# DLRM tower: interaction products two samples per matmul, with 32-wide sample slots, four Gram banks, a per-quadrant flip and single-buffered lookup banks

A Trainium2 kernel in raw Bass, reviewed for correctness before it was run.

## The reference

~~~python
import numpy as np
import jax
import jax.numpy as jnp
def _softmax(x, axis=-1):
    return jax.nn.softmax(x, axis=axis)
def _gelu(x):
    return jax.nn.gelu(x, approximate=True)
def _silu(x):
    return jax.nn.silu(x)
def _sigmoid(x):
    return jax.nn.sigmoid(x)
def _layernorm(x, axis=-1, eps=1e-05):
    m = jnp.mean(x, axis=axis, keepdims=True)
    v = jnp.var(x, axis=axis, keepdims=True)
    return (x - m) / jnp.sqrt(v + eps)
def _scatter_add(tgt, idx, src, axis=0):
    return tgt.at[idx].add(src)
def _segment_sum(src, seg, n):
    return jax.ops.segment_sum(src, seg, n)
kernel_name = 'mk_dlrm_tower_d1_rec_r8_282c28'
def setup_inputs(seed: int=0):
    np.random.seed(seed)
    _w = jnp.asarray
    def _rec_inputs():
        import jax
        import jax.numpy as jnp
        _tk = jax.random.key(seed)
        ids = jnp.stack([jax.random.randint(jax.random.fold_in(_tk, 200 + f), (2048,), 0, v, jnp.int32) for f, v in enumerate([1250, 1250, 125000, 1000, 1000, 1000, 12500, 1250, 1000, 1250, 1000, 1000, 1250, 12500, 1250, 12500, 1000, 1250, 1000, 1250, 12500, 1000, 1000, 12500, 1250, 12500])], axis=1)
        tbl_0 = 0.05 * jax.random.normal(jax.random.fold_in(_tk, 500 + 0), (1250, 128), jnp.float32)
        tbl_1 = 0.05 * jax.random.normal(jax.random.fold_in(_tk, 500 + 1), (1250, 128), jnp.float32)
        tbl_2 = 0.05 * jax.random.normal(jax.random.fold_in(_tk, 500 + 2), (125000, 128), jnp.float32)
        tbl_3 = 0.05 * jax.random.normal(jax.random.fold_in(_tk, 500 + 3), (1000, 128), jnp.float32)
        tbl_4 = 0.05 * jax.random.normal(jax.random.fold_in(_tk, 500 + 4), (1000, 128), jnp.float32)
        tbl_5 = 0.05 * jax.random.normal(jax.random.fold_in(_tk, 500 + 5), (1000, 128), jnp.float32)
        tbl_6 = 0.05 * jax.random.normal(jax.random.fold_in(_tk, 500 + 6), (12500, 128), jnp.float32)
        tbl_7 = 0.05 * jax.random.normal(jax.random.fold_in(_tk, 500 + 7), (1250, 128), jnp.float32)
        tbl_8 = 0.05 * jax.random.normal(jax.random.fold_in(_tk, 500 + 8), (1000, 128), jnp.float32)
        tbl_9 = 0.05 * jax.random.normal(jax.random.fold_in(_tk, 500 + 9), (1250, 128), jnp.float32)
        tbl_10 = 0.05 * jax.random.normal(jax.random.fold_in(_tk, 500 + 10), (1000, 128), jnp.float32)
        tbl_11 = 0.05 * jax.random.normal(jax.random.fold_in(_tk, 500 + 11), (1000, 128), jnp.float32)
        tbl_12 = 0.05 * jax.random.normal(jax.random.fold_in(_tk, 500 + 12), (1250, 128), jnp.float32)
        tbl_13 = 0.05 * jax.random.normal(jax.random.fold_in(_tk, 500 + 13), (12500, 128), jnp.float32)
        tbl_14 = 0.05 * jax.random.normal(jax.random.fold_in(_tk, 500 + 14), (1250, 128), jnp.float32)
        tbl_15 = 0.05 * jax.random.normal(jax.random.fold_in(_tk, 500 + 15), (12500, 128), jnp.float32)
        tbl_16 = 0.05 * jax.random.normal(jax.random.fold_in(_tk, 500 + 16), (1000, 128), jnp.float32)
        tbl_17 = 0.05 * jax.random.normal(jax.random.fold_in(_tk, 500 + 17), (1250, 128), jnp.float32)
        tbl_18 = 0.05 * jax.random.normal(jax.random.fold_in(_tk, 500 + 18), (1000, 128), jnp.float32)
        tbl_19 = 0.05 * jax.random.normal(jax.random.fold_in(_tk, 500 + 19), (1250, 128), jnp.float32)
        tbl_20 = 0.05 * jax.random.normal(jax.random.fold_in(_tk, 500 + 20), (12500, 128), jnp.float32)
        tbl_21 = 0.05 * jax.random.normal(jax.random.fold_in(_tk, 500 + 21), (1000, 128), jnp.float32)
        tbl_22 = 0.05 * jax.random.normal(jax.random.fold_in(_tk, 500 + 22), (1000, 128), jnp.float32)
        tbl_23 = 0.05 * jax.random.normal(jax.random.fold_in(_tk, 500 + 23), (12500, 128), jnp.float32)
        tbl_24 = 0.05 * jax.random.normal(jax.random.fold_in(_tk, 500 + 24), (1250, 128), jnp.float32)
        tbl_25 = 0.05 * jax.random.normal(jax.random.fold_in(_tk, 500 + 25), (12500, 128), jnp.float32)
        _rk = jax.random.fold_in(_tk, 7)
        r_dense_features = -0.000292821 + 1.00034 * jax.random.normal(jax.random.fold_in(_rk, 101), (2048, 128), jnp.float32)
        W_top1 = 0.0405887 * jax.random.normal(jax.random.fold_in(_tk, 801), (607, 512), jnp.float32)
        W_top2 = 0.0441942 * jax.random.normal(jax.random.fold_in(_tk, 802), (512, 256), jnp.float32)
        W_top3 = 0.0625 * jax.random.normal(jax.random.fold_in(_tk, 803), (256, 1), jnp.float32)
        b_top1 = jnp.zeros((512,), jnp.float32)
        b_top2 = jnp.zeros((256,), jnp.float32)
        return (r_dense_features, ids, tbl_0, tbl_1, tbl_2, tbl_3, tbl_4, tbl_5, tbl_6, tbl_7, tbl_8, tbl_9, tbl_10, tbl_11, tbl_12, tbl_13, tbl_14, tbl_15, tbl_16, tbl_17, tbl_18, tbl_19, tbl_20, tbl_21, tbl_22, tbl_23, tbl_24, tbl_25, W_top1, b_top1, W_top2, b_top2, W_top3)
    r_dense_features, ids, tbl_0, tbl_1, tbl_2, tbl_3, tbl_4, tbl_5, tbl_6, tbl_7, tbl_8, tbl_9, tbl_10, tbl_11, tbl_12, tbl_13, tbl_14, tbl_15, tbl_16, tbl_17, tbl_18, tbl_19, tbl_20, tbl_21, tbl_22, tbl_23, tbl_24, tbl_25, W_top1, b_top1, W_top2, b_top2, W_top3 = _rec_inputs()
    def _L0_rec_setup():
        import jax, jax.numpy as jnp
        import numpy as np
        F = 26
        _TRIU_I, _TRIU_J = np.triu_indices(F + 1, k=1)
        key = jax.random.key(seed)
        k1, k2 = jax.random.split(key)
        B, D = (4096, 128)
        dense_features = jax.random.normal(k1, (B, D), dtype=jnp.float32)
        sparse_features = jax.random.normal(k2, (B, F, D), dtype=jnp.float32)
        return {'dense_features': dense_features, 'sparse_features': sparse_features}
    _L0_rec_all = _L0_rec_setup()
    _L0_rec_in = {k: v for k, v in _L0_rec_all.items() if k in ()}
    del _L0_rec_all
    return {'r_dense_features': r_dense_features, 'ids': ids, 'tbl_0': tbl_0, 'tbl_1': tbl_1, 'tbl_2': tbl_2, 'tbl_3': tbl_3, 'tbl_4': tbl_4, 'tbl_5': tbl_5, 'tbl_6': tbl_6, 'tbl_7': tbl_7, 'tbl_8': tbl_8, 'tbl_9': tbl_9, 'tbl_10': tbl_10, 'tbl_11': tbl_11, 'tbl_12': tbl_12, 'tbl_13': tbl_13, 'tbl_14': tbl_14, 'tbl_15': tbl_15, 'tbl_16': tbl_16, 'tbl_17': tbl_17, 'tbl_18': tbl_18, 'tbl_19': tbl_19, 'tbl_20': tbl_20, 'tbl_21': tbl_21, 'tbl_22': tbl_22, 'tbl_23': tbl_23, 'tbl_24': tbl_24, 'tbl_25': tbl_25, 'W_top1': W_top1, 'b_top1': b_top1, 'W_top2': W_top2, 'b_top2': b_top2, 'W_top3': W_top3}
def reference(r_dense_features, ids, tbl_0, tbl_1, tbl_2, tbl_3, tbl_4, tbl_5, tbl_6, tbl_7, tbl_8, tbl_9, tbl_10, tbl_11, tbl_12, tbl_13, tbl_14, tbl_15, tbl_16, tbl_17, tbl_18, tbl_19, tbl_20, tbl_21, tbl_22, tbl_23, tbl_24, tbl_25, W_top1, b_top1, W_top2, b_top2, W_top3):
    import jax
    import jax.numpy as jnp
    def _L0_rec_ref(dense_features, sparse_features):
        import jax, jax.numpy as jnp
        import numpy as np
        F = 26
        _TRIU_I, _TRIU_J = np.triu_indices(F + 1, k=1)
        combined = jnp.concatenate([dense_features[:, None, :], sparse_features], axis=1)
        interactions = jnp.einsum('bfd,bgd->bfg', combined, combined)
        interactions_flat = interactions[:, _TRIU_I, _TRIU_J]
        return jnp.concatenate([dense_features, interactions_flat], axis=1)
    e = jnp.stack([tbl_0[ids[:, 0]], tbl_1[ids[:, 1]], tbl_2[ids[:, 2]], tbl_3[ids[:, 3]], tbl_4[ids[:, 4]], tbl_5[ids[:, 5]], tbl_6[ids[:, 6]], tbl_7[ids[:, 7]], tbl_8[ids[:, 8]], tbl_9[ids[:, 9]], tbl_10[ids[:, 10]], tbl_11[ids[:, 11]], tbl_12[ids[:, 12]], tbl_13[ids[:, 13]], tbl_14[ids[:, 14]], tbl_15[ids[:, 15]], tbl_16[ids[:, 16]], tbl_17[ids[:, 17]], tbl_18[ids[:, 18]], tbl_19[ids[:, 19]], tbl_20[ids[:, 20]], tbl_21[ids[:, 21]], tbl_22[ids[:, 22]], tbl_23[ids[:, 23]], tbl_24[ids[:, 24]], tbl_25[ids[:, 25]]], axis=1)
    z = _L0_rec_ref(r_dense_features, e)
    z = z.reshape(z.shape[0], -1)
    h = jnp.concatenate([z, r_dense_features], axis=1)
    h = jnp.maximum(h @ W_top1 + b_top1, 0.0)
    h = jnp.maximum(h @ W_top2 + b_top2, 0.0)
    y = h @ W_top3
    return y
_drawn_inputs = setup_inputs
def setup_inputs(seed=0):
    import zlib
    import numpy as np
    out = dict(_drawn_inputs(seed))
    spreads = {'b_top1': (0.0, 0.1), 'b_top2': (0.0, 0.1)}
    factors = {}
    for name, (base, spread) in spreads.items():
        noise = np.random.default_rng([zlib.crc32(name.encode()), seed]).standard_normal(out[name].shape)
        drawn = base * np.exp(spread * noise) if base else spread * noise
        out[name] = jnp.asarray(drawn.astype(out[name].dtype))
    for name, factor in factors.items():
        out[name] = (out[name] * factor).astype(out[name].dtype)
    return out
~~~

## The kernel before

This version passed the check below.

~~~python
from contextlib import ExitStack
import numpy as np
import concourse.bass as bass
from concourse import mybir
F32 = mybir.dt.float32
F16 = mybir.dt.float16
BF16 = mybir.dt.bfloat16
I16 = mybir.dt.int16
I32 = mybir.dt.int32
ALU = mybir.AluOpType
ACT = mybir.ActivationFunctionType
B, D, NF = 2048, 128, 27
NE = NF - 1
P = 128
TILES = B // P
SLOTS = 32
NJ = NF - 1
Q, G = 4, P // 4
N1, N2 = 512, 256
VOCAB = [1250, 1250, 125000, 1000, 1000, 1000, 12500, 1250, 1000, 1250, 1000, 1000, 1250, 12500, 1250,
         12500, 1000, 1250, 1000, 1250, 12500, 1000, 1000, 12500, 1250, 12500]
VS = 1000
VC = 8
VPAD = VC * P
NHOT = 8
PER_GROUP = 4
LOOKED = [f for f, v in enumerate(VOCAB) if v == VS][:NHOT]
FETCHED = [f for f in range(NE) if f not in LOOKED]
NFETCH = len(FETCHED)
SLOT_FEATURE = [0] + [f + 1 for f in FETCHED] + [f + 1 for f in LOOKED]
NFIRST = 8
def groups_of(t):
    slots = list(range(1, 1 + NFETCH))
    groups = [slots[a:a + PER_GROUP] for a in range(0, NFETCH, PER_GROUP)]
    if t < 2:
        extra = list(range(1 + NFETCH + NFIRST, NF))
        groups += [extra[a:a + PER_GROUP] for a in range(0, len(extra), PER_GROUP)]
    return groups
GROUPS = [(t, slots) for t in range(TILES) for slots in groups_of(t)]
FIRST = [[t for t, _ in GROUPS].index(t) for t in range(TILES)] + [len(GROUPS)]
PLACES = 14
ROWS_AT = [16 * sum(len(s) for _, s in GROUPS[i % PLACES:i + 1:PLACES]) for i in range(len(GROUPS))]
PER_PAIR = [NFIRST] + [NHOT] * (TILES // 2 - 1)
LOOK_AT = [sum(PER_PAIR[:k]) for k in range(TILES // 2 + 1)]
RING = 4
XT = 4
WIDE = 2 * P
HALVES = 2
ROW = P * NF + SLOTS - NF
BG = G // HALVES
RECTS = []
_at = 0
for _s in range(0, NJ, 3):
    _c = min(3, NJ - _s)
    RECTS.append((_s, _c, min(_s + 3, NJ), _at))
    _at += _c * RECTS[-1][2]
PAIRS = _at
KP = -(-PAIRS // P)
K1, K2 = KP + 1, N1 // P
M1, M2 = N1 // P, N2 // P
LOADS = 7
BATCHES = [(t, t + 1) for t in range(0, TILES - 2, 2)] + [(TILES - 2,), (TILES - 1,)]
PARTS = [(0, 1), (2, 3)]
def pair_rows():
    rows = np.full(KP * P, -1, np.int64)
    for s, c, r, off in RECTS:
        for a in range(c):
            for i in range(r):
                j = s + a + 1
                if i < j:
                    x, y = sorted((SLOT_FEATURE[i], SLOT_FEATURE[j]))
                    rows[off + a * r + i] = D + x * NF - x * (x + 1) // 2 + y - x - 1
    return rows
def build(nc, dense_t, ids, ids_hot, tables, hot_tables, w1p, w1a, w1b, b1, w2, b2, w3, out):
    with ExitStack() as ctx:
        def sb(name, shape, dt=F32):
            return ctx.enter_context(nc.sbuf_tensor(name, shape, dt))
        def sem(name):
            return ctx.enter_context(nc.semaphore(name))
        ident = sb("ident", [P, P])
        ids_sb = sb("ids_sb", [P, TILES, NE], I32)
        ids_16 = sb("ids_16", [P, 2, NHOT, WIDE], I16)
        row_of = sb("row_of", [P, VC])
        emb = sb("emb", [P, PLACES, PER_GROUP, D])
        parts = sb("parts", [P, NHOT, 3, VC, D], BF16)
        onehot = sb("onehot", [P, RING, VC, WIDE], BF16)
        xt = sb("xt", [P, XT, ROW])
        stage = emb[:, PLACES - 4:PLACES, :, :].rearrange("p (k c) f d -> p k (c f) d", k=2)
        late = sb("late", [P, NJ * SLOTS + KP * WIDE + M2 * WIDE])
        rest = late[:, 0:2 * VC * D].rearrange("p (k c d) -> p k c d", k=2, c=VC)
        turned = late[:, 0:NJ * SLOTS].rearrange("p (j g) -> p j g", j=NJ)
        pairs_t = late[:, NJ * SLOTS:NJ * SLOTS + KP * WIDE].rearrange("p (c s) -> p c s", c=KP)
        h2 = late[:, NJ * SLOTS + KP * WIDE:].rearrange("p (m s) -> p m s", m=M2)
        dense_sb = sb("dense_sb", [P, B])
        pairs = sb("pairs", [P, 2, KP * P])
        h1 = sb("h1", [P, M1, WIDE])
        y_sb = sb("y_sb", [1, 2, WIDE])
        w1_sb = sb("w1_sb", [P, K1, N1])
        w1b_sb = sb("w1b_sb", [P, N1])
        w2_sb = sb("w2_sb", [P, K2, N2])
        w3_sb = sb("w3_sb", [P, M2])
        b1_sb = sb("b1_sb", [P, M1])
        b2_sb = sb("b2_sb", [P, M2])
        p_fetch = ctx.enter_context(nc.psum_tensor("p_fetch", [P, 2, PER_GROUP, P], F32))
        p_hot = ctx.enter_context(nc.psum_tensor("p_hot", [P, 2, 512], F32))
        pgram = ctx.enter_context(nc.psum_tensor("pgram", [P, HALVES, 512], F32))
        pmix = ctx.enter_context(nc.psum_tensor("pmix", [P, 512], F32))
        ph1 = ctx.enter_context(nc.psum_tensor("ph1", [P, 512], F32))
        ppairs = pmix[:, 0:KP * P].rearrange("p (k s) -> p k s", k=KP)
        s_zero = sem("s_zero")
        s_ident = sem("s_ident")
        s_row_of = sem("s_row_of")
        s_pads = sem("s_pads")
        s_ids = [sem("s_ids_first"), sem("s_ids_rest")]
        s_ids_hot = [sem(f"s_ids_hot{k}") for k in range(2)]
        s_dense = sem("s_dense")
        s_weights = sem("s_weights")
        s_w1 = sem("s_w1")
        s_stage = [sem(f"s_stage{k}") for k in range(2)]
        s_part = [sem(f"s_part{k}") for k in range(3)]
        s_rest = sem("s_rest")
        s_hot = sem("s_hot")
        s_looked = sem("s_looked")
        s_rows = [sem(f"s_rows{k}") for k in range(PLACES)]
        s_turned = sem("s_turned")
        s_x_fetch = sem("s_x_fetch")
        s_x_hot = sem("s_x_hot")
        s_x_dense = sem("s_x_dense")
        s_gram = sem("s_gram")
        s_flip = sem("s_flip")
        s_pick = [sem("s_pick_dve"), sem("s_pick_act")]
        s_pp = sem("s_pp")
        s_pe = sem("s_pe")
        s_l1 = sem("s_l1")
        s_r1 = sem("s_r1")
        s_l2 = sem("s_l2")
        s_r2 = sem("s_r2")
        s_l3 = sem("s_l3")
        s_y = sem("s_y")
        s_out = [sem("s_out0"), sem("s_out1")]
        block = ctx.enter_context(nc.Block())
        def wait(eng, s, value):
            if value > 0:
                eng.wait_ge(s, value)
        def features(t, first, n):
            rows = xt[:, t % XT, 0:P * NF].rearrange("p (g q f) -> p q g f", q=Q, f=NF)
            return rows[:, :, :, first:first + n]
        def pairs_bank(t):
            return ppairs if t < TILES - 1 else p_fetch[:, len(GROUPS) % 2, 0:KP, :]
        last_ph1 = [p_hot[:, 1, 0:P], p_fetch[:, (len(GROUPS) - 1) % 2, 0, :], p_hot[:, 0, 0:P], ph1[:, 0:P]]
        last_ph2 = [pgram[:, m, 0:P] for m in range(M2)]
        def layer1_bank(b, part):
            return p_hot[:, 0, :] if part == 1 and b == len(BATCHES) - 2 else ph1
        def width(b):
            return P * len(BATCHES[b])
        @block.sync
        def _(sp):
            def load_ids_hot(k):
                if k >= 2:
                    sp.wait_ge(s_hot, LOOK_AT[k - 1])
                sp.dma_start(ids_16[:, k % 2, :, :].rearrange("p n s -> p (n s)"),
                             ids_hot[k:k + 1, :].partition_broadcast(P)).then_inc(s_ids_hot[k % 2], 16)
            def load_table(n):
                if n >= 2:
                    sp.wait_ge(s_rest, n - 1)
                sp.dma_start(stage[:, n % 2, :, :],
                             hot_tables[n].rearrange("(p c) d -> p c d", c=VC)).then_inc(s_stage[n % 2], 16)
            def store(b):
                sp.wait_ge(s_y, b + 1)
                first = P * BATCHES[b][0]
                sp.dma_start(out[first:first + width(b), :].rearrange("s o -> o s"),
                             y_sb[:, b % 2, 0:width(b)]).then_inc(s_out[b % 2], 16)
            sp.dma_start(ids_sb[:, 0, :], ids[:, 0, :]).then_inc(s_ids[0], 16)
            load_table(0)
            load_ids_hot(0)
            sp.dma_start(ids_sb[:, 1:TILES, :], ids[:, 1:TILES, :]).then_inc(s_ids[1], 16)
            load_table(1)
            load_table(2)
            sp.dma_start(dense_sb[:], dense_t).then_inc(s_dense, 16)
            load_table(3)
            load_ids_hot(1)
            for n in range(4, NHOT):
                load_table(n)
            loads = [(w1_sb[:, 0:KP, :], w1p.rearrange("(c p) n -> p c n", p=P)),
                     (w1_sb[:, KP, :], w1a), (w1b_sb[:], w1b),
                     (w2_sb[:], w2.rearrange("(c p) n -> p c n", p=P)),
                     (w3_sb[:], w3), (b1_sb[:], b1), (b2_sb[:], b2)]
            assert len(loads) == LOADS
            for dst, src in loads:
                sp.dma_start(dst, src).then_inc(s_weights, 16)
            for k in range(2, TILES // 2):
                load_ids_hot(k)
                if k >= 4:
                    store(k - 4)
            for b in range(TILES // 2 - 4, len(BATCHES)):
                store(b)
            for k in range(2):
                sp.wait_ge(s_out[k], 16 * len(BATCHES[k::2]))
        @block.gpsimd
        def _(pool):
            pool.memset(ident[:], 0.0).then_inc(s_zero, 1)
            pool.iota(row_of[:], pattern=[[1, VC]], base=0, channel_multiplier=VC,
                      allow_small_or_imprecise_dtypes=True).then_inc(s_row_of, 1)
            pool.wait_ge(s_zero, 1)
            pool.affine_select(out=ident[:], in_=ident[:], compare_op=ALU.not_equal, fill=1.0, base=0,
                               pattern=[[-1, P]], channel_multiplier=1).then_inc(s_ident, 1)
            def gather(i):
                t, slots = GROUPS[i]
                if i >= PLACES:
                    pool.wait_ge(s_turned, i - PLACES + 1)
                if i == PLACES - 4:
                    pool.wait_ge(s_rest, NHOT)
                for n, slot in enumerate(slots):
                    f = SLOT_FEATURE[slot] - 1
                    pool.indirect_dma_start(
                        out=emb[:, i % PLACES, n, :], out_offset=None, in_=tables[f],
                        in_offset=bass.IndirectOffsetOnAxis(ap=ids_sb[:, t, f:f + 1], axis=0),
                    ).then_inc(s_rows[i % PLACES], 16)
            pool.wait_ge(s_ids[0], 16)
            for i in range(FIRST[1]):
                gather(i)
            pool.wait_ge(s_ids[1], 16)
            for i in range(FIRST[1], len(GROUPS)):
                gather(i)
        @block.tensor
        def _(pe):
            def turn(t, g):
                i = FIRST[t] + g
                pe.wait_ge(s_rows[i % PLACES], ROWS_AT[i])
                wait(pe, s_x_fetch, i - 1)
                for n in range(len(GROUPS[i][1])):
                    last = pe.transpose(p_fetch[:, i % 2, n, :], emb[:, i % PLACES, n, :], ident[:])
                last.then_inc(s_turned, 1)
            def look(k, table):
                at = LOOK_AT[k] + table
                wait(pe, s_x_hot, at - 1)
                pe.wait_ge(s_hot, at + 1)
                if k < 2:
                    pe.wait_ge(s_part[2], table + 1)
                for part in range(3):
                    for v in range(VC):
                        last = pe.matmul(p_hot[:, at % 2, 0:WIDE], parts[:, table, part, v, :], onehot[:, at % RING, v, :],
                                         start=(part == 0 and v == 0), stop=(part == 2 and v == VC - 1))
                last.then_inc(s_looked, 1)
            def gram(t, half):
                if half == 0:
                    pe.wait_ge(s_x_fetch, FIRST[t + 1])
                    pe.wait_ge(s_x_hot, LOOK_AT[t // 2 + 1])
                    pe.wait_ge(s_x_dense, t + 1)
                wait(pe, s_flip, HALVES * (t - 1) + half + 1)
                for c in range(BG):
                    for q in range(Q):
                        first = ((half * BG + c) * Q + q) * NF
                        last = pe.matmul(pgram[SLOTS * q:SLOTS * q + SLOTS, half, c * NJ:c * NJ + NJ],
                                         xt[:, t % XT, first:first + SLOTS], xt[:, t % XT, first + 1:first + NF],
                                         start=True, stop=True)
                last.then_inc(s_gram, 1)
            def turn_pairs(t, b):
                for s in s_pick:
                    pe.wait_ge(s, t + 1)
                wait(pe, s_pe, t)
                if t < TILES - 1:
                    wait(pe, s_y, b)
                else:
                    pe.wait_ge(s_x_fetch, len(GROUPS))
                for c in range(KP):
                    last = pe.transpose(pairs_bank(t)[:, c, :], pairs[:, t % 2, bass.ts(c, P)], ident[:])
                last.then_inc(s_pp, 1)
            def layer1(b, part):
                n = width(b)
                pe.wait_ge(s_pe, BATCHES[b][-1] + 1)
                if b < len(BATCHES) - 2 or part == 0:
                    wait(pe, s_r1, 2 * b + part)
                else:
                    pe.wait_ge(s_x_hot, LOOK_AT[-1])
                if (b, part) == (0, 0):
                    pe.wait_ge(s_weights, 16 * LOADS)
                    pe.wait_ge(s_w1, 1)
                for at, m in enumerate(PARTS[part]):
                    for c in range(K1):
                        rhs = pairs_t[:, c, 0:n] if c < KP else dense_sb[:, P * BATCHES[b][0]:P * BATCHES[b][0] + n]
                        last = pe.matmul(layer1_bank(b, part)[:, at * n:at * n + n], w1_sb[:, c, bass.ts(m, P)], rhs,
                                         start=(c == 0), stop=(c == K1 - 1))
                last.then_inc(s_l1, 1)
            def layer2(b):
                n = width(b)
                wait(pe, s_y, b)
                for m in range(M2):
                    for c in range(K2):
                        if m == 0 and c % 2 == 0:
                            pe.wait_ge(s_r1, 2 * b + c // 2 + 1)
                        last = pe.matmul(pmix[:, m * n:m * n + n], w2_sb[:, c, bass.ts(m, P)], h1[:, c, 0:n],
                                         start=(c == 0), stop=(c == K2 - 1))
                last.then_inc(s_l2, 1)
            def layer3(b):
                n = width(b)
                pe.wait_ge(s_r2, b + 1)
                for c in range(M2):
                    last = pe.matmul(pmix[0:1, 0:n], w3_sb[:, c:c + 1], h2[:, c, 0:n], start=(c == 0),
                                     stop=(c == M2 - 1))
                last.then_inc(s_l3, 1)
            def last_layer1_dense():
                pe.wait_ge(s_x_fetch, len(GROUPS))
                pe.wait_ge(s_x_hot, LOOK_AT[-1])
                pe.wait_ge(s_r1, 2 * len(BATCHES) - 2)
                for m in range(M1):
                    pe.matmul(last_ph1[m], w1_sb[:, KP, bass.ts(m, P)], dense_sb[:, B - P:B], start=True, stop=False)
            def last_layers():
                b = len(BATCHES) - 1
                pe.wait_ge(s_pe, TILES)
                for m in range(M1):
                    for c in range(KP):
                        last = pe.matmul(last_ph1[m], w1_sb[:, c, bass.ts(m, P)], pairs_t[:, c, 0:P], start=False,
                                         stop=(c == KP - 1))
                    last.then_inc(s_l1, 1)
                for s in s_pick:
                    pe.wait_ge(s, TILES)
                for m in range(M2):
                    for c in range(K2):
                        if m == 0:
                            pe.wait_ge(s_r1, 2 * b + c + 1)
                        last = pe.matmul(last_ph2[m], w2_sb[:, c, bass.ts(m, P)], h1[:, c, 0:P], start=(c == 0),
                                         stop=(c == K2 - 1))
                    last.then_inc(s_l2, 1)
                pe.wait_ge(s_y, b)
                for c in range(M2):
                    pe.wait_ge(s_r2, b + c + 1)
                    last = pe.matmul(pmix[0:1, 0:P], w3_sb[:, c:c + 1], h2[:, c, 0:P], start=(c == 0), stop=(c == M2 - 1))
                last.then_inc(s_l3, 1)
            pe.wait_ge(s_ident, 1)
            for g in range(FIRST[1]):
                if g < NFIRST:
                    look(0, g)
                turn(0, g)
            for table in range(FIRST[1], NFIRST):
                look(0, table)
            pe.wait_ge(s_pads, 3)
            for t in range(1, TILES - 1):
                k = (t + 1) // 2
                if t % 2 == 1:
                    look(k, 0)
                    turn(t, 0)
                    gram(t - 1, 0)
                    look(k, 1)
                    turn(t, 1)
                    gram(t - 1, 1)
                    if t >= 3:
                        layer1((t - 3) // 2, 0)
                    turn(t, 2)
                    look(k, 2)
                    turn(t, 3)
                    if t >= 3:
                        layer1((t - 3) // 2, 1)
                    look(k, 3)
                    for g in range(4, FIRST[t + 1] - FIRST[t]):
                        turn(t, g)
                else:
                    look(k, 4)
                    turn(t, 0)
                    gram(t - 1, 0)
                    look(k, 5)
                    turn(t, 1)
                    if t >= 4:
                        layer2(t // 2 - 2)
                    gram(t - 1, 1)
                    turn(t, 2)
                    if t >= 4:
                        layer3(t // 2 - 2)
                    look(k, 6)
                    turn(t, 3)
                    turn_pairs(t - 2, t // 2 - 1)
                    look(k, 7)
                    turn_pairs(t - 1, t // 2 - 1)
                    turn(t, 4)
            t = TILES - 1
            pair, one, two = len(BATCHES) - 3, len(BATCHES) - 2, len(BATCHES) - 1
            turn(t, 0)
            gram(t - 1, 0)
            gram(t - 1, 1)
            layer1(pair, 0)
            turn(t, 1)
            layer1(pair, 1)
            turn(t, 2)
            layer2(pair)
            turn(t, 3)
            layer3(pair)
            turn_pairs(t - 1, one)
            layer1(one, 0)
            layer1(one, 1)
            layer2(one)
            turn(t, 4)
            gram(t, 0)
            gram(t, 1)
            last_layer1_dense()
            layer3(one)
            turn_pairs(t, two)
            last_layers()
        def pick(eng, copy, t, rects, engine):
            eng.wait_ge(s_flip, HALVES * (t + 1))
            wait(eng, s_pp, t - 1)
            for s, c, r, off in rects:
                last = copy(pairs[:, t % 2, off:off + c * r].rearrange("p (c r) -> p c r", c=c),
                            turned[:, s:s + c, 0:r])
            last.then_inc(s_pick[engine], 1)
        @block.vector
        def _(dve):
            def copy(dst, src):
                return dve.tensor_copy(dst, src)
            def first_rest(n):
                dve.wait_ge(s_part[0], n + 1)
                if n >= 2:
                    dve.wait_ge(s_part[2], n - 1)
                dve.tensor_tensor(rest[:, n % 2, :, :], stage[:, n % 2, :, :],
                                  parts[:, n, 0, :, :], ALU.subtract).then_inc(s_rest, 1)
            def last_part(n):
                dve.wait_ge(s_part[1], n + 1)
                dve.tensor_tensor(parts[:, n, 2, :, :], rest[:, n % 2, :, :],
                                  parts[:, n, 1, :, :], ALU.subtract).then_inc(s_part[2], 1)
            def make_hot(k, table):
                at = LOOK_AT[k] + table
                if table == 0:
                    dve.wait_ge(s_ids_hot[k % 2], 16 * (k // 2 + 1))
                wait(dve, s_looked, at - RING + 1)
                for v in range(VC):
                    last = dve.tensor_scalar(onehot[:, at % RING, v, :], ids_16[:, k % 2, table, :], row_of[:, v:v + 1],
                                             None, ALU.is_equal)
                last.then_inc(s_hot, 1)
            def make_hot_until(at, end):
                for n in range(at, min(end, LOOK_AT[-1])):
                    k = [n < a for a in LOOK_AT].index(True) - 1
                    make_hot(k, n - LOOK_AT[k])
                return max(at, min(end, LOOK_AT[-1]))
            def flip(t):
                dve.wait_ge(s_gram, HALVES * (t + 1))
                for s in s_pick:
                    wait(dve, s, t)
                dve.transpose(turned.rearrange("p j (b c) -> p j b c", b=HALVES),
                              pgram[:, :, 0:BG * NJ].rearrange("p b (c j) -> p j b c", c=BG)).then_inc(s_flip, HALVES)
            def relu2(b):
                n = width(b)
                dve.wait_ge(s_l2, b + 1)
                wait(dve, s_l3, b)
                for m in range(M2):
                    last = dve.tensor_scalar(h2[:, m, 0:n], pmix[:, m * n:m * n + n], b2_sb[:, m:m + 1], 0.0,
                                             ALU.add, ALU.max)
                last.then_inc(s_r2, 1)
            def put_y(b):
                dve.wait_ge(s_l3, b + 1)
                wait(dve, s_out[b % 2], 16 * (b // 2))
                copy(y_sb[:, b % 2, 0:width(b)], pmix[0:1, 0:width(b)]).then_inc(s_y, 1)
            dve.memset(xt[:, :, P * NF:ROW], 0.0).then_inc(s_pads, 1)
            for k in range(2):
                dve.memset(pairs[:, k, PAIRS:KP * P], 0.0).then_inc(s_pads, 1)
            dve.wait_ge(s_row_of, 1)
            first_rest(0)
            for n in range(NHOT):
                if n + 1 < NHOT:
                    first_rest(n + 1)
                last_part(n)
                make_hot_until(n, n + 1)
            made = make_hot_until(NHOT, NFIRST + RING)
            dve.wait_ge(s_part[2], NHOT)
            for t in range(1, TILES):
                made = make_hot_until(made, made + 1)
                made = make_hot_until(made, made + 1)
                if t % 2 == 0 and t >= 4:
                    relu2(t // 2 - 2)
                flip(t - 1)
                pick(dve, copy, t - 1, RECTS[0::2], 0)
                if t % 2 == 0 and t >= 4:
                    put_y(t // 2 - 2)
                made = make_hot_until(made, made + 1)
                made = make_hot_until(made, made + 1)
                if t == 2:
                    dve.wait_ge(s_weights, 16 * LOADS)
                    dve.tensor_tensor(w1_sb[:, KP, :], w1_sb[:, KP, :], w1b_sb[:], ALU.add).then_inc(s_w1, 1)
            t = TILES - 1
            pair, one, two = len(BATCHES) - 3, len(BATCHES) - 2, len(BATCHES) - 1
            relu2(pair)
            put_y(pair)
            relu2(one)
            flip(t)
            pick(dve, copy, t, RECTS[0::2], 0)
            put_y(one)
            dve.wait_ge(s_l3, two)
            for m in range(M2):
                dve.wait_ge(s_l2, two + m + 1)
                dve.tensor_scalar(h2[:, m, 0:P], last_ph2[m], b2_sb[:, m:m + 1], 0.0, ALU.add, ALU.max).then_inc(s_r2, 1)
            put_y(two)
        @block.scalar
        def _(act):
            def copy(dst, src):
                return act.activation(dst, src, ACT.Copy)
            def round_table(n):
                act.wait_ge(s_stage[n % 2], 16 * (n // 2 + 1))
                copy(parts[:, n, 0, :, :], stage[:, n % 2, :, :]).then_inc(s_part[0], 1)
            def round_rest(n):
                act.wait_ge(s_rest, n + 1)
                copy(parts[:, n, 1, :, :], rest[:, n % 2, :, :]).then_inc(s_part[1], 1)
            def free_x(t):
                wait(act, s_gram, HALVES * (t - XT + 1))
            def copy_dense(t):
                if t == 0:
                    act.wait_ge(s_dense, 16)
                free_x(t)
                copy(features(t, 0, 1)[:, :, :, 0], dense_sb[:, bass.ts(t, P)].rearrange("p (q g) -> p q g", q=Q)
                     ).then_inc(s_x_dense, 1)
            def copy_fetch(t, g):
                i = FIRST[t] + g
                act.wait_ge(s_turned, i + 1)
                if g == 0:
                    free_x(t)
                slots = GROUPS[i][1]
                copy(features(t, slots[0], len(slots)),
                     p_fetch[:, i % 2, 0:len(slots), :].rearrange("p f (q g) -> p q g f", q=Q)).then_inc(s_x_fetch, 1)
            def copy_hot(k, table):
                at = LOOK_AT[k] + table
                act.wait_ge(s_looked, at + 1)
                if table == 0:
                    free_x(2 * k + 1)
                t = 2 * k % XT
                rows = xt[:, t:t + 2, 0:P * NF].rearrange("p t (g q f) -> p t q g f", q=Q, f=NF)
                copy(rows[:, :, :, :, 1 + NFETCH + table],
                     p_hot[:, at % 2, 0:WIDE].rearrange("p (t q g) -> p t q g", t=2, q=Q)).then_inc(s_x_hot, 1)
            def copy_pairs(t):
                act.wait_ge(s_pp, t + 1)
                b = [t in tiles for tiles in BATCHES].index(True)
                wait(act, s_l1, 2 * b)
                at = P * (t - BATCHES[b][0])
                copy(pairs_t[:, :, at:at + P], pairs_bank(t)).then_inc(s_pe, 1)
            def relu1(b, part):
                n = width(b)
                act.wait_ge(s_l1, 2 * b + part + 1)
                wait(act, s_l2, b)
                for at, m in enumerate(PARTS[part]):
                    last = act.activation(h1[:, m, 0:n], layer1_bank(b, part)[:, at * n:at * n + n], ACT.Relu,
                                          bias=b1_sb[:, m:m + 1])
                last.then_inc(s_r1, 1)
            round_table(0)
            for n in range(NHOT):
                if n + 1 < NHOT:
                    round_table(n + 1)
                round_rest(n)
                if n == 2:
                    copy_dense(0)
                if n >= 2:
                    if n - 2 < NFIRST:
                        copy_hot(0, n - 2)
                    if n - 2 < FIRST[1]:
                        copy_fetch(0, n - 2)
            for table in range(NHOT - 2, NFIRST):
                copy_hot(0, table)
            copy_dense(1)
            for t in range(1, TILES - 1):
                k = (t + 1) // 2
                if t % 2 == 1:
                    copy_hot(k, 0)
                    copy_fetch(t, 0)
                    copy_hot(k, 1)
                    copy_fetch(t, 1)
                    copy_dense(t + 1)
                    pick(act, copy, t - 1, RECTS[1::2], 1)
                    if t >= 3:
                        relu1((t - 3) // 2, 0)
                    copy_fetch(t, 2)
                    copy_hot(k, 2)
                    copy_fetch(t, 3)
                    if t >= 3:
                        relu1((t - 3) // 2, 1)
                    copy_hot(k, 3)
                    for g in range(4, FIRST[t + 1] - FIRST[t]):
                        copy_fetch(t, g)
                else:
                    copy_hot(k, 4)
                    copy_fetch(t, 0)
                    copy_hot(k, 5)
                    copy_fetch(t, 1)
                    copy_dense(t + 1)
                    copy_fetch(t, 2)
                    pick(act, copy, t - 1, RECTS[1::2], 1)
                    copy_hot(k, 6)
                    copy_fetch(t, 3)
                    copy_pairs(t - 2)
                    copy_hot(k, 7)
                    copy_pairs(t - 1)
                    copy_fetch(t, 4)
            t = TILES - 1
            pair, one, two = len(BATCHES) - 3, len(BATCHES) - 2, len(BATCHES) - 1
            copy_fetch(t, 0)
            pick(act, copy, t - 1, RECTS[1::2], 1)
            relu1(pair, 0)
            copy_fetch(t, 1)
            relu1(pair, 1)
            copy_fetch(t, 2)
            copy_fetch(t, 3)
            copy_pairs(t - 1)
            relu1(one, 0)
            relu1(one, 1)
            copy_fetch(t, 4)
            pick(act, copy, t, RECTS[1::2], 1)
            copy_pairs(t)
            act.wait_ge(s_l2, two)
            for m in range(M1):
                act.wait_ge(s_l1, 2 * two + m + 1)
                act.activation(h1[:, m, 0:P], last_ph1[m], ACT.Relu, bias=b1_sb[:, m:m + 1]).then_inc(s_r1, 1)
def kernel(**inputs):
    import concourse.bacc as bacc
    from concourse.bass_utils import run_bass_kernel_spmd
    w1 = np.asarray(inputs["W_top1"])
    rows = pair_rows()
    w1p = np.zeros((KP * P, N1), w1.dtype)
    w1p[rows >= 0] = w1[rows[rows >= 0]]
    ids = np.asarray(inputs["ids"])
    arrays = {
        "dense_t": np.asarray(inputs["r_dense_features"]).T,
        "ids": ids.reshape(TILES, P, NE).transpose(1, 0, 2),
        "ids_hot": ids[:, LOOKED].astype(np.int16).reshape(TILES // 2, WIDE, NHOT).transpose(0, 2, 1)
                   .reshape(TILES // 2, NHOT * WIDE),
        **{f"tbl_{f}": inputs[f"tbl_{f}"] for f in FETCHED},
        **{f"tbl_{f}": np.pad(np.asarray(inputs[f"tbl_{f}"]), ((0, VPAD - VS), (0, 0))) for f in LOOKED},
        "w1p": w1p, "w1a": w1[0:D], "w1b": w1[w1.shape[0] - D:],
        "b1": np.asarray(inputs["b_top1"]).reshape(M1, P).T,
        "w2": inputs["W_top2"], "b2": np.asarray(inputs["b_top2"]).reshape(M2, P).T,
        "w3": np.asarray(inputs["W_top3"]).reshape(M2, P).T,
    }
    arrays = {n: np.ascontiguousarray(a) for n, a in arrays.items()}
    nc = bacc.Bacc("TRN2", target_bir_lowering=False, num_devices=1)
    aps = {n: nc.dram_tensor(n, a.shape, mybir.dt.from_np(a.dtype), kind="ExternalInput").ap()
           for n, a in arrays.items()}
    out = nc.dram_tensor("out", (B, 1), F32, kind="ExternalOutput").ap()
    build(nc, aps["dense_t"], aps["ids"], aps["ids_hot"], {f: aps[f"tbl_{f}"] for f in range(NE)},
          [aps[f"tbl_{f}"] for f in LOOKED], aps["w1p"], aps["w1a"], aps["w1b"], aps["b1"], aps["w2"], aps["b2"],
          aps["w3"], out)
    return run_bass_kernel_spmd(nc, [arrays], core_ids=[0]).results[0]["out"]
~~~

## The change

The change halves the number of interaction matmuls by putting two neighbouring samples into one 64-column stationary operand, keeping only the two diagonal blocks of each result. Each sample in `xt` therefore gets a 32-wide slot with zeroed padding, and `pgram` grows to four PSUM banks. These are paid for by making `p_fetch` and `p_hot` single banks. The flip becomes four 32-partition transposes, each choosing its diagonal block, and the PE, ACT and DVE programs are reordered so that transposes and lookups alternate around the single banks.

~~~diff
--- before.py
+++ after.py
@@ -45,10 +45,11 @@
 RING = 4
 XT = 4
 WIDE = 2 * P
 HALVES = 2
-ROW = P * NF + SLOTS - NF
-BG = G // HALVES
+ROW = P * SLOTS
+GB = 2
+PB = G // HALVES // GB
 RECTS = []
 _at = 0
 for _s in range(0, NJ, 3):
     _c = min(3, NJ - _s)
@@ -100,11 +101,11 @@
         w2_sb = sb("w2_sb", [P, K2, N2])
         w3_sb = sb("w3_sb", [P, M2])
         b1_sb = sb("b1_sb", [P, M1])
         b2_sb = sb("b2_sb", [P, M2])
-        p_fetch = ctx.enter_context(nc.psum_tensor("p_fetch", [P, 2, PER_GROUP, P], F32))
-        p_hot = ctx.enter_context(nc.psum_tensor("p_hot", [P, 2, 512], F32))
-        pgram = ctx.enter_context(nc.psum_tensor("pgram", [P, HALVES, 512], F32))
+        p_fetch = ctx.enter_context(nc.psum_tensor("p_fetch", [P, PER_GROUP, P], F32))
+        p_hot = ctx.enter_context(nc.psum_tensor("p_hot", [P, 512], F32))
+        pgram = ctx.enter_context(nc.psum_tensor("pgram", [P, HALVES * GB, 512], F32))
         pmix = ctx.enter_context(nc.psum_tensor("pmix", [P, 512], F32))
         ph1 = ctx.enter_context(nc.psum_tensor("ph1", [P, 512], F32))
         ppairs = pmix[:, 0:KP * P].rearrange("p (k s) -> p k s", k=KP)
         s_zero = sem("s_zero")
@@ -142,16 +143,16 @@
         def wait(eng, s, value):
             if value > 0:
                 eng.wait_ge(s, value)
         def features(t, first, n):
-            rows = xt[:, t % XT, 0:P * NF].rearrange("p (g q f) -> p q g f", q=Q, f=NF)
+            rows = xt[:, t % XT, :].rearrange("p (g q f) -> p q g f", q=Q, f=SLOTS)
             return rows[:, :, :, first:first + n]
         def pairs_bank(t):
-            return ppairs if t < TILES - 1 else p_fetch[:, len(GROUPS) % 2, 0:KP, :]
-        last_ph1 = [p_hot[:, 1, 0:P], p_fetch[:, (len(GROUPS) - 1) % 2, 0, :], p_hot[:, 0, 0:P], ph1[:, 0:P]]
-        last_ph2 = [pgram[:, m, 0:P] for m in range(M2)]
+            return ppairs if t < TILES - 1 else p_fetch[:, 0:KP, :]
+        last_ph1 = [p_hot[:, 0:P], ph1[:, 0:P], pgram[:, 0, 0:P], pgram[:, 1, 0:P]]
+        last_ph2 = [pgram[:, 2 + m, 0:P] for m in range(M2)]
         def layer1_bank(b, part):
-            return p_hot[:, 0, :] if part == 1 and b == len(BATCHES) - 2 else ph1
+            return p_hot if part == 1 and b == len(BATCHES) - 2 else ph1
         def width(b):
             return P * len(BATCHES[b])
         @block.sync
         def _(sp):
@@ -226,35 +227,36 @@
         def _(pe):
             def turn(t, g):
                 i = FIRST[t] + g
                 pe.wait_ge(s_rows[i % PLACES], ROWS_AT[i])
-                wait(pe, s_x_fetch, i - 1)
+                wait(pe, s_x_fetch, i)
                 for n in range(len(GROUPS[i][1])):
-                    last = pe.transpose(p_fetch[:, i % 2, n, :], emb[:, i % PLACES, n, :], ident[:])
+                    last = pe.transpose(p_fetch[:, n, :], emb[:, i % PLACES, n, :], ident[:])
                 last.then_inc(s_turned, 1)
             def look(k, table):
                 at = LOOK_AT[k] + table
-                wait(pe, s_x_hot, at - 1)
+                wait(pe, s_x_hot, at)
                 pe.wait_ge(s_hot, at + 1)
                 if k < 2:
                     pe.wait_ge(s_part[2], table + 1)
                 for part in range(3):
                     for v in range(VC):
-                        last = pe.matmul(p_hot[:, at % 2, 0:WIDE], parts[:, table, part, v, :], onehot[:, at % RING, v, :],
+                        last = pe.matmul(p_hot[:, 0:WIDE], parts[:, table, part, v, :], onehot[:, at % RING, v, :],
                                          start=(part == 0 and v == 0), stop=(part == 2 and v == VC - 1))
                 last.then_inc(s_looked, 1)
             def gram(t, half):
                 if half == 0:
                     pe.wait_ge(s_x_fetch, FIRST[t + 1])
                     pe.wait_ge(s_x_hot, LOOK_AT[t // 2 + 1])
                     pe.wait_ge(s_x_dense, t + 1)
-                wait(pe, s_flip, HALVES * (t - 1) + half + 1)
-                for c in range(BG):
-                    for q in range(Q):
-                        first = ((half * BG + c) * Q + q) * NF
-                        last = pe.matmul(pgram[SLOTS * q:SLOTS * q + SLOTS, half, c * NJ:c * NJ + NJ],
-                                         xt[:, t % XT, first:first + SLOTS], xt[:, t % XT, first + 1:first + NF],
-                                         start=True, stop=True)
+                wait(pe, s_flip, Q * t)
+                for c in range(GB * PB):
+                    bank, at = GB * half + c // PB, c % PB * 2 * NJ
+                    for h in range(2):
+                        first = ((half * GB * PB + c) * Q + 2 * h) * SLOTS
+                        both = xt[:, t % XT, first:first + 2 * SLOTS]
+                        last = pe.matmul(pgram[2 * SLOTS * h:2 * SLOTS * (h + 1), bank, at:at + 2 * NJ], both,
+                                         both.rearrange("p (q f) -> p q f", q=2)[:, :, 1:NF], start=True, stop=True)
                 last.then_inc(s_gram, 1)
             def turn_pairs(t, b):
                 for s in s_pick:
                     pe.wait_ge(s, t + 1)
@@ -298,13 +300,12 @@
                 for c in range(M2):
                     last = pe.matmul(pmix[0:1, 0:n], w3_sb[:, c:c + 1], h2[:, c, 0:n], start=(c == 0),
                                      stop=(c == M2 - 1))
                 last.then_inc(s_l3, 1)
-            def last_layer1_dense():
-                pe.wait_ge(s_x_fetch, len(GROUPS))
-                pe.wait_ge(s_x_hot, LOOK_AT[-1])
+            def last_layer1_dense(blocks):
                 pe.wait_ge(s_r1, 2 * len(BATCHES) - 2)
-                for m in range(M1):
+                pe.wait_ge(s_flip, Q * (TILES if blocks[-1] == M1 - 1 else TILES - 1))
+                for m in blocks:
                     pe.matmul(last_ph1[m], w1_sb[:, KP, bass.ts(m, P)], dense_sb[:, B - P:B], start=True, stop=False)
             def last_layers():
                 b = len(BATCHES) - 1
                 pe.wait_ge(s_pe, TILES)
@@ -336,43 +337,41 @@
                 look(0, table)
             pe.wait_ge(s_pads, 3)
             for t in range(1, TILES - 1):
                 k = (t + 1) // 2
+                turn(t, 0)
+                gram(t - 1, 0)
                 if t % 2 == 1:
                     look(k, 0)
-                    turn(t, 0)
-                    gram(t - 1, 0)
-                    look(k, 1)
                     turn(t, 1)
                     gram(t - 1, 1)
+                    look(k, 1)
                     if t >= 3:
                         layer1((t - 3) // 2, 0)
                     turn(t, 2)
                     look(k, 2)
                     turn(t, 3)
                     if t >= 3:
                         layer1((t - 3) // 2, 1)
-                    look(k, 3)
                     for g in range(4, FIRST[t + 1] - FIRST[t]):
                         turn(t, g)
+                    look(k, 3)
                 else:
                     look(k, 4)
-                    turn(t, 0)
-                    gram(t - 1, 0)
-                    look(k, 5)
                     turn(t, 1)
                     if t >= 4:
                         layer2(t // 2 - 2)
+                    look(k, 5)
+                    turn(t, 2)
                     gram(t - 1, 1)
-                    turn(t, 2)
                     if t >= 4:
                         layer3(t // 2 - 2)
                     look(k, 6)
                     turn(t, 3)
                     turn_pairs(t - 2, t // 2 - 1)
+                    turn(t, 4)
                     look(k, 7)
                     turn_pairs(t - 1, t // 2 - 1)
-                    turn(t, 4)
             t = TILES - 1
             pair, one, two = len(BATCHES) - 3, len(BATCHES) - 2, len(BATCHES) - 1
             turn(t, 0)
             gram(t - 1, 0)
@@ -390,14 +389,15 @@
             layer2(one)
             turn(t, 4)
             gram(t, 0)
             gram(t, 1)
-            last_layer1_dense()
+            last_layer1_dense((0, 1))
             layer3(one)
             turn_pairs(t, two)
+            last_layer1_dense((2, 3))
             last_layers()
         def pick(eng, copy, t, rects, engine):
-            eng.wait_ge(s_flip, HALVES * (t + 1))
+            eng.wait_ge(s_flip, Q * (t + 1))
             wait(eng, s_pp, t - 1)
             for s, c, r, off in rects:
                 last = copy(pairs[:, t % 2, off:off + c * r].rearrange("p (c r) -> p c r", c=c),
                             turned[:, s:s + c, 0:r])
@@ -433,10 +433,13 @@
             def flip(t):
                 dve.wait_ge(s_gram, HALVES * (t + 1))
                 for s in s_pick:
                     wait(dve, s, t)
-                dve.transpose(turned.rearrange("p j (b c) -> p j b c", b=HALVES),
-                              pgram[:, :, 0:BG * NJ].rearrange("p b (c j) -> p j b c", c=BG)).then_inc(s_flip, HALVES)
+                for q in range(Q):
+                    rows = slice(SLOTS * q, SLOTS * q + SLOTS)
+                    src = pgram[rows, :, 0:PB * 2 * NJ].rearrange("p b (c s j) -> p s j b c", c=PB, s=2)
+                    dve.transpose(turned[rows].rearrange("p j (b c) -> p j b c", b=HALVES * GB),
+                                  src[:, q % 2, :, :, :]).then_inc(s_flip, 1)
             def relu2(b):
                 n = width(b)
                 dve.wait_ge(s_l2, b + 1)
                 wait(dve, s_l3, b)
@@ -447,9 +450,10 @@
             def put_y(b):
                 dve.wait_ge(s_l3, b + 1)
                 wait(dve, s_out[b % 2], 16 * (b // 2))
                 copy(y_sb[:, b % 2, 0:width(b)], pmix[0:1, 0:width(b)]).then_inc(s_y, 1)
-            dve.memset(xt[:, :, P * NF:ROW], 0.0).then_inc(s_pads, 1)
+            places = xt[:].rearrange("p k (s f) -> p (k s) f", f=SLOTS)
+            dve.memset(places[:, :, NF:SLOTS], 0.0).then_inc(s_pads, 1)
             for k in range(2):
                 dve.memset(pairs[:, k, PAIRS:KP * P], 0.0).then_inc(s_pads, 1)
             dve.wait_ge(s_row_of, 1)
             first_rest(0)
@@ -461,14 +465,17 @@
             made = make_hot_until(NHOT, NFIRST + RING)
             dve.wait_ge(s_part[2], NHOT)
             for t in range(1, TILES):
                 made = make_hot_until(made, made + 1)
-                made = make_hot_until(made, made + 1)
-                if t % 2 == 0 and t >= 4:
-                    relu2(t // 2 - 2)
+                if t % 2 == 0:
+                    if t >= 4:
+                        relu2(t // 2 - 2)
+                    made = make_hot_until(made, made + 1)
                 flip(t - 1)
                 pick(dve, copy, t - 1, RECTS[0::2], 0)
-                if t % 2 == 0 and t >= 4:
+                if t % 2 == 1:
+                    made = make_hot_until(made, made + 1)
+                elif t >= 4:
                     put_y(t // 2 - 2)
                 made = make_hot_until(made, made + 1)
                 made = make_hot_until(made, made + 1)
                 if t == 2:
@@ -511,18 +518,18 @@
                 if g == 0:
                     free_x(t)
                 slots = GROUPS[i][1]
                 copy(features(t, slots[0], len(slots)),
-                     p_fetch[:, i % 2, 0:len(slots), :].rearrange("p f (q g) -> p q g f", q=Q)).then_inc(s_x_fetch, 1)
+                     p_fetch[:, 0:len(slots), :].rearrange("p f (q g) -> p q g f", q=Q)).then_inc(s_x_fetch, 1)
             def copy_hot(k, table):
                 at = LOOK_AT[k] + table
                 act.wait_ge(s_looked, at + 1)
                 if table == 0:
                     free_x(2 * k + 1)
                 t = 2 * k % XT
-                rows = xt[:, t:t + 2, 0:P * NF].rearrange("p t (g q f) -> p t q g f", q=Q, f=NF)
+                rows = xt[:, t:t + 2, :].rearrange("p t (g q f) -> p t q g f", q=Q, f=SLOTS)
                 copy(rows[:, :, :, :, 1 + NFETCH + table],
-                     p_hot[:, at % 2, 0:WIDE].rearrange("p (t q g) -> p t q g", t=2, q=Q)).then_inc(s_x_hot, 1)
+                     p_hot[:, 0:WIDE].rearrange("p (t q g) -> p t q g", t=2, q=Q)).then_inc(s_x_hot, 1)
             def copy_pairs(t):
                 act.wait_ge(s_pp, t + 1)
                 b = [t in tiles for tiles in BATCHES].index(True)
                 wait(act, s_l1, 2 * b)
@@ -552,39 +559,38 @@
                 copy_hot(0, table)
             copy_dense(1)
             for t in range(1, TILES - 1):
                 k = (t + 1) // 2
+                copy_fetch(t, 0)
                 if t % 2 == 1:
                     copy_hot(k, 0)
-                    copy_fetch(t, 0)
+                    copy_fetch(t, 1)
                     copy_hot(k, 1)
-                    copy_fetch(t, 1)
                     copy_dense(t + 1)
-                    pick(act, copy, t - 1, RECTS[1::2], 1)
                     if t >= 3:
                         relu1((t - 3) // 2, 0)
                     copy_fetch(t, 2)
+                    pick(act, copy, t - 1, RECTS[1::2], 1)
                     copy_hot(k, 2)
                     copy_fetch(t, 3)
                     if t >= 3:
                         relu1((t - 3) // 2, 1)
-                    copy_hot(k, 3)
                     for g in range(4, FIRST[t + 1] - FIRST[t]):
                         copy_fetch(t, g)
+                    copy_hot(k, 3)
                 else:
                     copy_hot(k, 4)
-                    copy_fetch(t, 0)
-                    copy_hot(k, 5)
                     copy_fetch(t, 1)
                     copy_dense(t + 1)
+                    copy_hot(k, 5)
                     copy_fetch(t, 2)
                     pick(act, copy, t - 1, RECTS[1::2], 1)
                     copy_hot(k, 6)
                     copy_fetch(t, 3)
                     copy_pairs(t - 2)
+                    copy_fetch(t, 4)
                     copy_hot(k, 7)
                     copy_pairs(t - 1)
-                    copy_fetch(t, 4)
             t = TILES - 1
             pair, one, two = len(BATCHES) - 3, len(BATCHES) - 2, len(BATCHES) - 1
             copy_fetch(t, 0)
             pick(act, copy, t - 1, RECTS[1::2], 1)
~~~

## The check

The check is the build for the chip, then a run in the instruction-level simulator with its race detector on. The run must end, and the outputs must be finite and agree with the reference within bounds. The ways it can end:

A. it passes
B. a data race: two accesses to the same memory (SBUF, PSUM or DRAM) that nothing orders, a PSUM bank conflict among them
C. a semaphore race: a wait that different increments can meet, or an increment or clear that is not ordered with a wait and can change what the wait sees
D. deadlock or hang: instructions wait on each other for ever, whether the build finds the cycle, the simulator stops, or the run times out
E. NaN or inf turns up in an output or on the way
F. wrong values: finite, but they differ from the reference by more than the check allows
G. a read of memory that was never written or still holds another tile's data, or an access out of bounds
H. the build refuses the kernel: no space, an operand or instruction that the hardware rules do not allow, or a check of the builder such as low-precision accumulation
I. the chip stops the program with an error

## The review, before the run

**Space.** PSUM holds `p_fetch` 1, `p_hot` 1, `pgram` 4, `pmix` 1 and `ph1` 1: exactly 8 banks. In SBUF `xt` grows from 55,376 to 65,536 bytes per partition. The total comes to about 210,370 bytes. The Trainium skill's SBUF page gives about 208 KiB (212,992 bytes) usable, so it fits with roughly 2.6 KB spare.

**Gram layout.** With `GB = 2` and `PB = 8`, matmul (half, c, h) takes group g = 16·half + c and quadrants 2h and 2h+1. It writes partitions 64h to 64h+63, in bank 2·half + c//8, at column 52·(c%8). The last column used is 415, inside the bank. Quadrant q needs block s = q%2, which is what `src[:, q % 2, :, :, :]` selects. The (b, c) order gives g = 8b + c, so `turned[32q+g, j, f]` means what it did before. Every matmul has `start=True, stop=True`, so clearing written-bits harms nothing.

**Padding.** The stationary operand now reads f = 27..31 of every slot. `places[:, :, NF:SLOTS]` zeroes all 4·128 slots, and PE waits for `s_pads` 3. ACT's interleaved feature writes touch only f < 27. They also come after `s_rest` 3, which DVE signals after the memset.

**pgram reuse.** Both halves of gram(t) wait for `s_flip` at `Q * t`, meaning all four transposes of flip(t-1). Picks wait for `Q * (t + 1)`. Only DVE increments the semaphore, 4 per tile and 64 in all. Flip waits for both picks of the previous tile before rewriting `turned`.

**Single banks.** Turn i waits for `s_x_fetch >= i`, and look n waits for `s_x_hot >= n`. Each copy waits for index + 1. Both directions are therefore ordered.

**Deadlock, the main risk.**
- Tile t performs looks 4t+4..4t+7. DVE makes 4t+8..4t+11 in the same tile, each waiting for the look four earlier, so one-hots stay one tile ahead.
- Odd tile, PE: turn0, gram0, look0, turn1, gram1, look1, layer1, turn2, look2, turn3, layer1, turn4, look3. ACT copies run in the same order. ACT's pick follows copy_fetch 2, after gram1 was issued; DVE's flip needs only look0 and gram1.
- Even tile: relu2 needs layer2, which precedes look 5. The second make needs look 5, flip needs gram1, and layer3 needs relu2; all point backwards. `turn_pairs(t-2)` needs put_y, which needs layer3 earlier on PE. Turn4 needs copy_fetch 3, which ACT issues before `copy_pairs(t-2)`.
- `copy_hot(k,0)` waits through `free_x(2k+1)` for gram(t-2), which finished in the previous PE tile.
- The startup loop interleaves looks, turns, `round_table` and `round_rest` without a cycle. Make 5 needs look 1, which needs copy_hot 0, after `round_rest(2)`.

**Tail.** `last_ph1[0]` and `[1]` use `p_hot` and `ph1`. Both are free after `s_r1` 16, because relu1(7,1) reads `p_hot` and relu1(7,0) reads `ph1`. `last_ph1[2]` and `[3]` use pgram banks 0 and 1, and `last_ph2` uses banks 2 and 3. All wait for `s_flip` 64 through `last_layer1_dense((2, 3))`. ACT and DVE then read one bank while PE writes another. `turn_pairs(15)` writes `p_fetch` after `s_x_fetch` 80. The open groups in `p_hot` and `ph1` see no other `start=True` before they finish.

**pmix, pairs, h2, onehot.** The moved calls keep their waits: `s_pe`, `s_y`, `s_pp`, `s_l3` and `s_looked`. Counts match through t = 15, and the makes become no-ops at 64.

**Builder rules.** The moving operand is `[128, 2, 26]` against an output `[64, 52]`, so free sizes match although ranks differ. The output starts at partitions 0 or 64, which are legal column tiles. The transpose operands keep three free dimensions as before, and 32 partitions starting at 32q is one block row. `turned[rows]` indexes an access pattern partially.

**Numerics.** The kept products are the same fp32 dot products, and the off-diagonal blocks are never read.

The least trusted place is the new gram matmul together with the four sliced transposes, for operand acceptance. The single-bank instruction order is next.

A 0.87, B 0.03, C 0.01, D 0.03, E 0.005, F 0.015, G 0.01, H 0.025, I 0.005

Forecast: A

## The result

The version passed the check. It also gave the right result on a Trainium2 chip.

## Which parts matter

Each of these was run through the same check:

- the change without its part at lines 451 to 524 (from `dve.memset(xt[:, :, P * NF:ROW], 0.0).then_inc(s_pads, 1)`) of the kernel before: was refused by the build ("IndexError: too many indices for AP: access pattern is 2-dimensional, but 3 were indexed /   line 633, in kernel: build(nc, aps["dense_t"], aps["ids"], aps["ids_hot"], {f: aps[f"tbl_{f}"] for f in range(NE)}, /   line 493, in build: @block.scalar")

## Why

The unchanged run settles the outcome: the version passed the check and was right on a Trainium2 chip. The arguments below say why the risky places hold.

**Gram blocks.** The stationary operand is `xt[:, t % XT, first:first + 2 * SLOTS]`, two samples in quadrants 2h and 2h+1. Row 32·s+i of a result therefore belongs to sample s of the two, and column 26·s'+j to moving sample s'. Only s = s' is wanted.

Quadrant q = 2h+s, so s = q%2, which is what `src[:, q % 2, :, :, :]` takes. Selecting with `q // 2` would pick cross-sample products for q = 1 and q = 2. The numbers would be finite and wrong (not run).

**Column and bank arithmetic.** `GB * half + c // PB` gives banks 0..3, and `c % PB * 2 * NJ` reaches at most 364, with the block ending at 416. The flip order (b, c) gives group 8b+c, the same numbering as before. All matmuls have `start=True, stop=True`, on disjoint columns or, for the two values of h, on the same columns in other quadrants. The Trainium skill's PSUM page says the first-matmul flag clears written-bits and not data, so earlier blocks in the bank survive.

**Padding.** Slots f = 27..31 now sit in every sample and are read as stationary columns. `places[:, :, NF:SLOTS]` zeroes them, and PE waits with `pe.wait_ge(s_pads, 3)`. The moving side uses `1:NF` and never reads them. Their result rows are never picked either, since r is at most 26. Keeping the old memset of the row's end would have left never-written columns in the operand (not run by itself).

**pgram reuse.** Each of the four flips reads its quadrant in all four banks. A new gram half writes every quadrant of its two banks, so it needs all four flips. `wait(pe, s_flip, Q * t)` demands exactly that. The old `HALVES * (t - 1) + half + 1` would by itself no longer demand all four (not run).

**Single banks.** Turn i waits for `s_x_fetch` at i, so copy i-1 is finished. Copy i waits for `s_turned` at i+1. `p_hot` follows the same pattern. Keeping `i - 1` would leave copy i-1 unordered against transpose i. Waiting for `i + 1` would make turn i, which precedes copy i through `s_turned`, wait for that copy (neither run).

**Order of the programs.** With one bank each, PE and ACT now list turns, looks and their copies in the same order in odd and even tiles. The one-hots stay one tile ahead: `made` is 12 entering t = 1, and make 12 needs only look 8, the first lookup of that tile. No wait traced in the review points forward.

**Tail.** `last_ph1[0]` and `[1]` use `p_hot` and `ph1`, free at `s_r1` 16. Blocks 2 and 3 use pgram banks 0 and 1, and `Q * (TILES if blocks[-1] == M1 - 1 else TILES - 1)` makes them wait for `s_flip` 64. Issuing all four blocks behind 60 would let PE overwrite the last tile's products before or during the flip (not run).

**The left-out run.** Without the part that starts at the memset line, the build refused with "IndexError: too many indices for AP: access pattern is 2-dimensional, but 3 were indexed", in the scalar block. ACT's first reader of a reshaped bank there is `copy_hot`, whose old form is `p_hot[:, at % 2, 0:WIDE]` on the now two-dimensional `p_hot`. That fits the message. It shows only that readers must follow the new rank.

That run stopped before any simulation, so it says nothing of the memset, the DVE order or the races. Which of the reorderings is needed, and how much time the change saves, is not settled.

## On a chip

The chip gave the right result, so numerics and operand acceptance are not left open. The check counts a PSUM bank conflict as a race, and none was reported. The Trainium skill's PSUM page describes two of PE, ACT and DVE meeting in one bank and quadrant as an error with wrong data rather than a stall. In the tile loop the waits on `s_flip`, `s_x_fetch` and `s_x_hot` order PE's new writes to `pgram`, `p_fetch` and `p_hot` behind the reads before them.

## The review in hindsight

The forecast was right. Two steps decided it. One was working out the diagonal block, ending in "Quadrant q needs block s = q%2, which is what `src[:, q % 2, :, :, :]` selects". The other was listing the PE order of the odd tile, holding ACT's copies against it, and walking the waits of the even tile, with the one-hot count beside them.

The place it trusted least, operand acceptance of the new matmul and the sliced transposes, was accepted by the build.

One check was not written down. The review never walks every use of `p_hot` and `p_fetch` to see that its index count fits the new rank, though the left-out run shows the build refusing a stale access with one index too many. The padding argument could also have added that the results of slots 27..31 are never picked, since every `r` is at most 26.

## What to carry to other kernels

When a buffer loses a dimension, visit every writer and reader: an access with too many indices is refused by the build, as the left-out run shows, but a stale access whose index count still fits the new rank would not meet that refusal. When two buffers become one, the wait of the writer must move from index minus one to index, and the engines on both sides must list their work in compatible orders. When one reading instruction is split into several with one increment each, a writer that overwrites what all of them read must wait for the full new count, itself or through an engine that has waited for it. When a matmul is widened to compute blocks that are not wanted, derive from the quadrant number which block is kept.
